# A change to a kernel

A Trainium2 kernel in raw Bass. Each change is traced through the code before it is run; then its result is given, and at the end why.

## The inputs

The reference program's inputs, by name, type and shape:

~~~text
x: float32 [4, 512, 512]
ctx_2048: float32 [4, 64, 512]
mask_BxS2_ik0: int32 [4, 64]
mask_BxS2_bf1: bool [4, 64]
L0_xattn_ln1_scale: float32 [512]
L0_xattn_ln1_offset: float32 [512]
L0_xattn_wq1: float32 [512, 2048]
L0_xattn_bq1: float32 [2048]
L0_xattn_wk1: float32 [512, 2048]
L0_xattn_bk1: float32 [2048]
L0_xattn_wv1: float32 [512, 2048]
L0_xattn_bv1: float32 [2048]
L0_xattn_wo1: float32 [2048, 512]
L0_xattn_bo1: float32 [512]
L0_xattn_bias_k1: float32 [1, 1, 16, 128]
L0_xattn_bias_v1: float32 [1, 1, 16, 128]
L0_xattn_ln2_scale: float32 [512]
L0_xattn_ln2_offset: float32 [512]
L0_xattn_wq2: float32 [512, 2048]
L0_xattn_bq2: float32 [2048]
L0_xattn_wk2: float32 [512, 2048]
L0_xattn_bk2: float32 [2048]
L0_xattn_wv2: float32 [512, 2048]
L0_xattn_bv2: float32 [2048]
L0_xattn_wo2: float32 [2048, 512]
L0_xattn_bo2: float32 [512]
L0_xattn_bias_k2: float32 [1, 1, 16, 128]
L0_xattn_bias_v2: float32 [1, 1, 16, 128]
L0_xattn_ln_mlp_scale: float32 [512]
L0_xattn_ln_mlp_offset: float32 [512]
L0_xattn_w_fc1: float32 [512, 2048]
L0_xattn_b_fc1: float32 [2048]
L0_xattn_w_fc2: float32 [2048, 512]
L0_xattn_b_fc2: float32 [512]
L1_xattn_w_q: float32 [512, 512]
L1_xattn_w_k: float32 [512, 512]
L1_xattn_w_v: float32 [512, 512]
L1_xattn_w_o: float32 [512, 512]
L1_xattn_alpha: float32 []
L2_xattn_q_w: float32 [512, 512]
L2_xattn_q_b: float32 [512]
L2_xattn_kv_w: float32 [512, 1024]
L2_xattn_kv_b: float32 [1024]
L2_xattn_out_w: float32 [512, 512]
L2_xattn_out_b: float32 [512]
L2_xattn_postnorm_w: float32 [512]
L2_xattn_mlp_w1: float32 [512, 2048]
L2_xattn_mlp_b1: float32 [2048]
L2_xattn_mlp_w2: float32 [2048, 512]
L2_xattn_mlp_b2: float32 [512]
L3_xattn_ln1_w: float32 [512]
L3_xattn_ln1_b: float32 [512]
L3_xattn_q_w: float32 [512, 512]
L3_xattn_q_b: float32 [512]
L3_xattn_k_w: float32 [512, 512]
L3_xattn_k_b: float32 [512]
L3_xattn_v_w: float32 [512, 512]
L3_xattn_v_b: float32 [512]
L3_xattn_cproj_w: float32 [512, 512]
L3_xattn_cproj_b: float32 [512]
L3_xattn_ln2_w: float32 [512]
L3_xattn_ln2_b: float32 [512]
L3_xattn_fc_w: float32 [512, 2048]
L3_xattn_fc_b: float32 [2048]
L3_xattn_proj_w: float32 [2048, 512]
L3_xattn_proj_b: float32 [512]
~~~

## The kernel

This version passes the check below. Parts that the changes do not touch are left out, as marked.

~~~python
from contextlib import ExitStack
import concourse.bass as bass
from concourse import mybir
F32 = mybir.dt.float32
F32R = mybir.dt.float32r
I32 = mybir.dt.int32
U8 = mybir.dt.uint8
ALU = mybir.AluOpType
ACT = mybir.ActivationFunctionType
AX = mybir.AxisListType
P = 128
B = 4
S = 512
C = 64
D = 512
KT = D // P
TOK = B * S
TILES = TOK // P
TPB = S // P
CTOK = B * C
F = 2048
FB = F // D
H = 16
HK0 = 128
HG = 4
HD = D // H
BLOCKS = {}
def _count_blocks():
    at = 0
# ... lines 30 to 55 left out
class Net:
    def __init__(self, nc, ctx, dram):
        self.nc, self.ctx, self.dram, self.stage_sems = nc, ctx, dram, []
        self.x = self.sbuf("x", [P, TILES, D], F32)
        self.ctx_f = self.sbuf("ctx_f", [P, KT, CTOK], F32)
        self.ident = self.sbuf("ident", [P, P], F32)
        self.columns = self.sbuf("columns", [P, N_COLUMNS], F32)
    def sbuf(self, name, shape, dt, ctx=None):
        return (ctx or self.ctx).enter_context(self.nc.sbuf_tensor(name, shape, dt))
# ... lines 65 to 74 left out
        at = COLUMNS[name] + j
        return self.columns[:, at:at + 1]
    def row_broadcast(self, name):
        return self.dram["rows"][ROWS[name]:ROWS[name] + 1, :].to_broadcast([P, D])
# ... lines 79 to 85 left out
def load_stage(n):
    nc = n.nc
    with ExitStack() as mem:
# ... lines 89 to 91 left out
        ident_ready, ctx_turned, ctx_ready = n.sem("ident_ready"), n.sem("ctx_turned"), n.sem("ctx_ready")
# ... lines 93 to 113 left out
        def _(dve):
            dve.wait_ge(ctx_turned, 1)
            dve.tensor_copy(n.ctx_f[:, :, :], turned[:, :, 0:CTOK]).then_inc(ctx_ready, 1)
            dve.wait_ge(ctx_ready, 1)
def normalise_stage(n, tag, src, scale, offset, kind, eps, parts=None, plain=None, first_block=None, src_dram=None, preload=()):
    nc = n.nc
    RING = 2 * KT
    with ExitStack() as mem:
        rows = n.sbuf(f"{tag}_rows", [P, 2, TPB, D], F32, mem)
# ... lines 123 to 127 left out
        scaled = n.sbuf(f"{tag}_scaled", [P, RING if parts else 1, D], F32, mem)
# ... lines 129 to 132 left out
        rows_ready, tile_turned = n.sem(f"{tag}_rows_ready"), n.sem(f"{tag}_turned_ready")
# ... lines 134 to 159 left out
        def _(dve):
# ... lines 161 to 166 left out
            def rows_of(c):
# ... lines 168 to 170 left out
                if kind == "none":
                    if c >= 2:
                        dve.wait_ge(tile_turned, KT * (c - 1))
                    for j in range(TPB):
                        last = dve.tensor_copy(rows[:, half, j, :], src[:, c * TPB + j, :])
                    last.then_inc(rows_ready, 1)
# ... lines 177 to 181 left out
                if kind == "rms":
                    link(dve.tensor_tensor(second[:, half, :], mean_var[:, half, :, 0], mean_var[:, half, :, 0], ALU.mult))
                    link(dve.tensor_tensor(second[:, half, :], second[:, half, :], mean_var[:, half, :, 1], ALU.add))
                    dve.tensor_scalar(second[:, half, :], second[:, half, :], eps, None, ALU.add).then_inc(variance_ready, 1)
                else:
                    dve.tensor_scalar(second[:, half, :], mean_var[:, half, :, 1], eps, None, ALU.add).then_inc(variance_ready, 1)
            def scale_rows(c):
# ... lines 189 to 193 left out
                for j in range(TPB):
                    if kind == "rms":
                        last = dve.tensor_scalar(rows[:, half, j, :], src[:, c * TPB + j, :], inverse[:, half, j:j + 1],
                                                 None, ALU.mult)
                    else:
                        last = dve.tensor_scalar(rows[:, half, j, :], src[:, c * TPB + j, :], mean_var[:, half, j, 0:1],
                                                 inverse[:, half, j:j + 1], ALU.subtract, ALU.mult)
                last.then_inc(rows_ready, 1)
            def split(c):
                hi, lo = parts
                for k in range(KT):
                    i = c * KT + k
                    here = slice(c * S, (c + 1) * S)
                    dve.wait_ge(scaled_ready, i + 1)
                    dve.tensor_tensor(lo[:, k, here], scaled[:, i % RING, :], hi[:, k, here].bitcast(F32),
# ... lines 209 to 222 left out
        def _(pe):
            for c in range(B):
                pe.wait_ge(rows_ready, c + 1)
                for k in range(KT):
                    if c >= 2:
                        pe.wait_ge(scaled_ready, (c - 2) * KT + k + 1)
                    for j in range(TPB):
                        last = pe.transpose(turned[:, c % 2, k, j * P:(j + 1) * P], rows[:, c % 2, j, k * P:(k + 1) * P],
# ... lines 231 to 233 left out
        def _(act):
# ... lines 235 to 237 left out
            def turned_out(c):
                for k in range(KT):
                    i = c * KT + k
                    act.wait_ge(tile_turned, i + 1)
                    here = slice(c * S, (c + 1) * S)
                    outs = [plain[:, k, here]] if plain is not None else [parts[0][:, k, here], scaled[:, i % RING, :]]
                    if parts and i >= RING:
                        act.wait_ge(split_done, i - RING + 1)
# ... lines 246 to 255 left out
def add_bias(n, pool, row, added):
    for t in range(TILES):
        pool.tensor_tensor(n.x[:, t, :], n.x[:, t, :], row[:, :], ALU.add).then_inc(added, 1)
def l0_attention_stage(n, tag, norm, blocks, bias_row):
    nc = n.nc
    K1 = C + 1
    W = HG * K1
# ... lines 263 to 265 left out
    with ExitStack() as mem:
# ... lines 267 to 269 left out
        values = n.sbuf(f"{tag}_values", [P, HG, CTOK], F32, mem)
# ... lines 271 to 287 left out
        probs_hi, probs_lo = (n.sbuf(f"{tag}_probs_T_{w}", [P, 2, HG // 2, S], F32R, mem) for w in ("hi", "lo"))
# ... lines 289 to 292 left out
        turned = n.psum(f"{tag}_turned", [P, 2, S], mem)
        added = n.psum(f"{tag}_added", [P, 2, D], mem)
        scratch = n.dram[f"{tag}_scratch"]
        s = {k: n.sem(f"{tag}_{k}") for k in (
            "wk_loaded", "wv_loaded", "wq_loaded", "wo_loaded", "biases_loaded", "learnt_zeroed", "bias_added",
            "prep_done", "prep_out", "logits_done", "logits_read", "shifted", "exped", "chain",
            "probs_ready", "turned_done", "turned_out", "turned_hi", "map_hi", "map_split", "out_done", "out_added", "learnt_stored", "learnt_p_stored", "learnt_loaded",
# ... lines 300 to 329 left out
        def _(pe):
            pe.sem_inc(s["turned_done"], 4)
            pe.sem_inc(s["out_done"], 8)
            def prepare(g):
# ... lines 334 to 340 left out
                for w, loaded in ((wk, "wk_loaded"), (wv, "wv_loaded")):
                    pe.wait_ge(s[loaded], 16 * (g + 1))
                    for h in range(HG):
                        out = bank()
                        for k in range(KT):
                            last = pe.matmul(out[:, 0:CTOK], w[:, k, h * P:(h + 1) * P], n.ctx_f[:, k, :],
# ... lines 347 to 351 left out
                for h in range(HG):
                    for t in range(CTOK // P):
                        out = bank()
                        pe.matmul(out, values[:, h, t * P:(t + 1) * P], wo[:, h, :], start=True, stop=True)\
# ... lines 356 to 380 left out
            def turn(g, b):
                pe.wait_ge(s["probs_ready"], g * B + b + 1)
                for pair in range(HG // 2):
                    pe.wait_ge(s["turned_out"], 2 * (g * B + b) + pair + 1)
                    for j in range(TPB):
                        last = pe.transpose(turned[:, pair, j * P:(j + 1) * P],
                                            probs[:, b % 2, j, 2 * pair:2 * pair + 2, :].rearrange("p h c -> p (h c)"),
                                            n.ident[:, :])
                    last.then_inc(s["turned_done"], 1)
            def out_tile(g, b, j):
# ... lines 391 to 394 left out
                pe.wait_ge(s["out_added"], TPB * (g * B + b) + j + 1)
                tokens = slice(j * P, (j + 1) * P)
                for pair in range(HG // 2):
                    last = product3(pe, added[:, j % 2, :],
                                    (probs_hi[:, b % 2, pair, tokens], probs_lo[:, b % 2, pair, tokens]),
                                    (map_hi[:, pair, b, :], map_lo[:, pair, b, :]), pair == 0, pair == HG // 2 - 1)
                last.then_inc(s["out_done"], 1)
# ... lines 402 to 427 left out
            for t in range(TILES):
                if t % TPB == 0:
                    pe.wait_ge(s["turned_out"], 2 * groups + t // TPB + 3)
                pe.wait_ge(s["out_added"], TPB * groups + t + 1)
                pe.matmul(added[:, t % 2, :], learnt_T[:, t, :], learnt_map[:, :], start=True, stop=True)\
                    .then_inc(s["out_done"], 1)
        @block.scalar
        def _(act):
# ... lines 436 to 440 left out
            def prepare(g):
# ... lines 442 to 457 left out
                for h in range(HG):
                    act.activation(values[:, h, :], bank()[:, 0:CTOK], ACT.Identity, bias=biases[:, 2, h:h + 1])\
                        .then_inc(s["prep_out"], 1)
                    i += 1
                for h in range(HG):
                    rows = slice(h % 2 * C, h % 2 * C + C)
                    for t in range(CTOK // P):
                        b = bank()
                        act.copy(whole_map[h // 2][rows, 2 * t, :], b[0:C, :])
                        act.copy(whole_map[h // 2][rows, 2 * t + 1, :], b[C:2 * C, :]).then_inc(s["prep_out"], 1)
# ... lines 468 to 481 left out
            def turned_copies(g, b):
                act.wait_ge(s["out_done"], TPB * (g * B + b) + 4)
                for pair in range(HG // 2):
                    act.wait_ge(s["turned_done"], 2 * (g * B + b) + pair + 5)
                    act.copy(probs_hi[:, b % 2, pair, :], turned[:, pair, :]).then_inc(s["turned_hi"], 1)
# ... lines 487 to 498 left out
            for first in (0, LOW, AGAIN):
                act.dma_start(learnt_raw[first:first + H, :], scratch).then_inc(s["learnt_loaded"], 16)
            act.wait_ge(s["out_done"], TPB * (H // HG) * B + 8)
# ... lines 502 to 506 left out
        def _(dve):
            dve.sem_inc(s["logits_read"], 1)
            dve.sem_inc(s["out_added"], 2)
            dve.sem_inc(s["learnt_p_stored"], 16)
            LINKS = 3
            def shift(g, b, between=lambda step: None):
                dve.wait_ge(s["logits_done"], g * B + b + 1)
                flat = soft[:, b % 2, :, :, :].rearrange("p t h c -> p t (h c)")
                add = query_bias[:, b, :, :].rearrange("p h c -> p (h c)").unsqueeze(1).to_broadcast([P, TPB, W])
                dve.tensor_tensor(flat, wide[:, :, 0:W], add, ALU.add).then_inc(s["logits_read"], 1)
                between(0)
                dve.wait_ge(s["logits_read"], g * B + b + 2)
                rows = soft[:, b % 2, :, :, :].rearrange("p t h c -> p (t h) c")
                dve.tensor_reduce(top[:, b % 2, :], rows, AX.X, ALU.max).then_inc(s["chain"], 1)
                between(1)
                dve.wait_ge(s["chain"], LINKS * (g * B + b) + 1)
                dve.tensor_tensor(rows, rows, top[:, b % 2, :].unsqueeze(2).to_broadcast([P, TPB * HG, K1]),
                                  ALU.subtract).then_inc(s["shifted"], 1)
            def normalise(g, b):
                rows = soft[:, b % 2, :, :, :].rearrange("p t h c -> p (t h) c")
                dve.wait_ge(s["exped"], g * B + b + 1)
                dve.tensor_reduce(total[:, b % 2, :], rows, AX.X, ALU.add).then_inc(s["chain"], 1)
# ... lines 529 to 534 left out
                dve.tensor_tensor(learnt_p[:, b * TPB:(b + 1) * TPB, :].rearrange("p t h -> p (t h)"), rows[:, :, C],
                                  inverse[:, b % 2, :], ALU.mult)
                dve.tensor_tensor(probs[:, b % 2, :, :, :].rearrange("p t h c -> p (t h) c"), rows[:, :, 0:C],
                                  inverse[:, b % 2, :].unsqueeze(2).to_broadcast([P, TPB * HG, C]),
                                  ALU.mult).then_inc(s["probs_ready"], 1)
            def split_map(g):
                for pair in range(HG // 2):
                    dve.wait_ge(s["prep_out"], g * PREP + MAPS + (pair + 1) * CTOK // C)
                    whole = whole_map[pair]
                    dve.tensor_copy(map_hi[:, pair, :, :], whole).then_inc(s["map_hi"], 1)
                    dve.wait_ge(s["map_hi"], g * (HG // 2) + pair + 1)
                    dve.tensor_tensor(map_lo[:, pair, :, :], whole, map_hi[:, pair, :, :].bitcast(F32), ALU.subtract)\
                        .then_inc(s["map_split"], 1)
            def split_probs(g, b):
                for pair in range(HG // 2):
                    dve.wait_ge(s["turned_hi"], 2 * (g * B + b) + pair + 1)
                    dve.tensor_tensor(probs_lo[:, b % 2, pair, :], turned[:, pair, :], probs_hi[:, b % 2, pair, :].bitcast(F32),
                                      ALU.subtract).then_inc(s["turned_out"], 1)
            def add_out(at, t):
                dve.wait_ge(s["bias_added"], t + 1)
                dve.wait_ge(s["out_done"], at + 9)
                dve.tensor_tensor(n.x[:, t, :], added[:, t % 2, :], n.x[:, t, :], ALU.add).then_inc(s["out_added"], 1)
            def add_outs(g, b, first, end):
                for j in range(first, end):
                    add_out(TPB * (g * B + b) + j, b * TPB + j)
            with dve.Fori(0, H // HG) as g:
                split_map(g)
                shift(g, 0)
                for b in range(B):
# ... lines 564 to 567 left out
                    elif b + 1 < B:
# ... lines 569 to 594 left out
def l1_attention_stage(n, tag, turned_x, weights, preload):
    nc = n.nc
    SCALE = float(D) ** -0.5
    with ExitStack() as mem:
# ... lines 599 to 601 left out
        values = n.sbuf(f"{tag}_values", [P, KT, CTOK], F32, mem)
# ... lines 603 to 607 left out
        probs_T = n.sbuf(f"{tag}_probs_T", [C, 2, S], F32, mem)
        work = n.psum(f"{tag}_work", [P, 2, 512], mem)
        score = n.psum(f"{tag}_score", [P, 2, TPB, 2 * C], mem)
        turned = n.psum(f"{tag}_turned", [P, 2, S], mem)
        added = n.psum(f"{tag}_added", [P, 2, D], mem)
        alpha_loaded, preloaded = n.sem(f"{tag}_alpha_loaded"), n.sem(f"{tag}_preloaded")
        s = {k: n.sem(f"{tag}_{k}") for k in ("prep_done", "prep_out", "logits_done", "chain", "shifted", "exped",
                                              "probs_ready", "turned_done", "turned_out", "out_done", "out_added")}
# ... lines 616 to 623 left out
        def _(pe):
# ... lines 625 to 629 left out
            for w in (wk, wv):
                for m in range(KT):
                    out = bank()
                    for k in range(KT):
                        last = pe.matmul(out[:, 0:CTOK], w[:, k, m * P:(m + 1) * P], n.ctx_f[:, k, :], start=k == 0, stop=k == KT - 1)
# ... lines 635 to 644 left out
            for b in range(B):
                out = bank()
                for k in range(KT):
                    last = pe.matmul(out[0:C, :], values[:, k, b * C:(b + 1) * C], wo[:, k, :], start=k == 0, stop=k == KT - 1)
# ... lines 649 to 661 left out
            for b in range(B):
# ... lines 663 to 671 left out
                for j in range(TPB):
                    t = b * TPB + j
                    if t >= 2:
                        pe.wait_ge(s["out_added"], t - 1)
                    pe.matmul(added[:, t % 2, :], probs_T[:, b % 2, j * P:(j + 1) * P], value_map[:, b, :], start=True, stop=True)\
                        .then_inc(s["out_done"], 1)
        @block.scalar
        def _(act):
            act.wait_ge(alpha_loaded, 16)
            for i in range(4 * KT):
                act.wait_ge(s["prep_done"], i + 1)
                if i < 3 * KT:
                    to = (keys, values, key_map)[i // KT]
# ... lines 685 to 688 left out
            for b in range(B):
# ... lines 690 to 692 left out
                if b >= 2:
                    act.wait_ge(s["out_done"], (b - 1) * TPB)
                act.copy(probs_T[:, b % 2, :], turned[0:C, b % 2, :]).then_inc(s["turned_out"], 1)
        @block.vector
        def _(dve):
            def softmax(b):
# ... lines 699 to 706 left out
                dve.tensor_reduce(total[:, u, :], soft[:, u, :, :], AX.X, ALU.add).then_inc(s["chain"], 1)
                dve.wait_ge(s["chain"], 3 * b + 2)
                dve.reciprocal(inverse[:, u, :], total[:, u, :]).then_inc(s["chain"], 1)
                dve.wait_ge(s["chain"], 3 * b + 3)
                if b >= 2:
                    dve.wait_ge(s["turned_done"], b - 1)
                dve.tensor_tensor(probs[:, u, :, :], soft[:, u, :, :], inverse[:, u, :].unsqueeze(2).to_broadcast([P, TPB, C]),
                                  ALU.mult).then_inc(s["probs_ready"], 1)
            softmax(0)
            for b in range(B):
                for j in range(TPB):
                    t = b * TPB + j
                    dve.wait_ge(s["out_done"], t + 1)
                    dve.tensor_tensor(n.x[:, t, :], added[:, t % 2, :], n.x[:, t, :], ALU.add).then_inc(s["out_added"], 1)
                if b + 1 < B:
                    softmax(b + 1)
def l2_attention_stage(n, tag, weights):
    nc = n.nc
    KEYS = S + C
    HALF = KEYS // 2
    CHUNKS = S // P + 1
    GROUPS = H // 4
    ALL = B * GROUPS
    TILES_OF = 4 * TPB
    RING = 3
    ROW, LAST = 96, 99
    INV = 1.0 / HD
    with ExitStack() as mem:
        wq, wk, wv, wo = weights
        bq_scaled = n.sbuf(f"{tag}_bq_scaled", [P, 16], F32, mem)
        bv_row, bo_row = n.sbuf(f"{tag}_bv_row", [P, D], F32, mem), n.sbuf(f"{tag}_bo_row", [P, D], F32, mem)
        keep = n.sbuf(f"{tag}_keep", [1, CTOK], I32, mem)
        mask = n.sbuf(f"{tag}_mask", [1, CTOK], F32R, mem)
        ones = n.sbuf(f"{tag}_ones", [P, HD], F32, mem)
        rows = n.sbuf(f"{tag}_rows", [P, TPB, D], F32, mem)
        source = n.sbuf(f"{tag}_source", [P, KT, KEYS], F32, mem)
        projected = n.sbuf(f"{tag}_projected", [P, 2, KEYS], F32, mem)
        q_parts = n.sbuf(f"{tag}_q_parts", [P, 2, 2, S], F32R, mem)
        k_parts = n.sbuf(f"{tag}_k_parts", [P, 2, 2, KEYS], F32R, mem)
        q_stack = n.sbuf(f"{tag}_q_stack", [P, 2, 4, S], F32R, mem)
        k_stack = n.sbuf(f"{tag}_k_stack", [P, 2, 4, KEYS], F32R, mem)
# ... lines 748 to 753 stand in the diff
        slot = n.psum(f"{tag}_slot", [P, 4, 512], mem)
        across = n.psum(f"{tag}_across", [P, 2, S], mem)
        gathered = n.psum(f"{tag}_gathered", [P, S], mem)
        totals = n.psum(f"{tag}_totals", [P, S], mem)
        stack_loaded = [[n.sem(f"{tag}_stack{a}_{j}_loaded") for j in range(4)] for a in range(2)]
        mask_loaded = [n.sem(f"{tag}_mask{a}_loaded") for a in range(2)]
# ... lines 760 to 766 stand in the diff
            return 16 * 6 * (g // 2 + 1)
        def turns(g):
            return g % GROUPS == 1 and g // GROUPS + 1 < B
        def tops_use(g):
            return sum(1 + 4 * CHUNKS + (KT if turns(h) else 0) for h in range(g))
        def across_use(g, c, j):
            return tops_use(g) + 1 + 4 * c + j + (c if turns(g) else 0)
        def turn_use(g, c):
            return across_use(g, c, 3) + 1
        def keys_of(c):
            return slice(c * P, min((c + 1) * P, KEYS))
        def height(c):
            return P if c < CHUNKS - 1 else C
        block = mem.enter_context(nc.Block())
        @block.sync
        def _(sp):
            def load_stack(g):
                a, b, m = g % 2, g // GROUPS, g % GROUPS
                sp.wait_ge(s["parts_ready"], g + 1)
                if g >= 2:
                    sp.wait_ge(s["across_done"], tops_use(g - 1))
                if m < 2:
                    sp.dma_start(k_stack[ROW:ROW + 1, a, :, S:KEYS].bitcast(F32),
                                 mask[:, b * C:(b + 1) * C].bitcast(F32).unsqueeze(1).to_broadcast([1, 4, C])).then_inc(mask_loaded[a], 16)
                for j in range(4):
                    mine = slice(32 * j, 32 * j + 32)
                    for c in range(3):
                        third = slice(32 * c, 32 * c + 32)
                        sp.dma_start(q_stack[third, a, j, :].bitcast(F32), q_parts[mine, a, c // 2, :].bitcast(F32)).then_inc(stack_loaded[a][j], 16)
                        sp.dma_start(k_stack[third, a, j, :].bitcast(F32), k_parts[mine, a, c % 2, :].bitcast(F32)).then_inc(stack_loaded[a][j], 16)
            sp.dma_start(keep[:, :], n.dram["keep_l2"]).then_inc(s["consts_loaded"], 16)
            sp.dma_start(bv_row[:, :], n.row_broadcast(f"{tag}_bv")).then_inc(s["consts_loaded"], 16)
            sp.dma_start(bo_row[:, :], n.row_broadcast(f"{tag}_bo")).then_inc(s["consts_loaded"], 16)
            sp.wait_ge(s["setup"], 2)
            sp.wait_ge(s["zeroed"], 5)
            load_stack(0)
            load_stack(1)
            for g in range(ALL):
                b = g // GROUPS
                if g + 2 < ALL:
                    load_stack(g + 2)
                if g % GROUPS == GROUPS - 1:
                    sp.wait_ge(s["out_added"], TPB * (b + 1))
                    sp.dma_start(n.dram["l2_rows"][:, b * TPB:(b + 1) * TPB, :], rows[:, :, :]).then_inc(s["rows_stored"], 16)
            sp.wait_ge(s["rows_stored"], 16 * B)
        @block.gpsimd
        def _(pool):
            pool.tensor_copy(source[:, :, S:KEYS], n.ctx_f[:, :, 0:C]).then_inc(s["ctx_ready"], 1)
            pool.wait_ge(s["ctx_ready"], 1)
            pool.memset(q_stack[ROW:ROW + 1, :, :, :].bitcast(F32), 1.0).then_inc(s["zeroed"], 1)
            pool.memset(k_stack[ROW:P, :, :, :].bitcast(F32), 1.0).then_inc(s["zeroed"], 1)
            pool.wait_ge(s["zeroed"], 2)
            pool.memset(k_stack[ROW:ROW + 1, :, :, :].bitcast(F32), 0.0).then_inc(s["zeroed"], 1)
            pool.wait_ge(s["zeroed"], 3)
            pool.memset(top_parts[:, :, :, :], 0.0).then_inc(s["zeroed"], 1)
            pool.wait_ge(s["zeroed"], 4)
# ... lines 823 to 835 stand in the diff
                for k in range(KT):
                    for j in range(TPB):
                        last = pe.transpose(slot[:, k, j * P:(j + 1) * P], n.x[:, j, k * P:(k + 1) * P], n.ident[:, :])
                    last.then_inc(s["input_turned"], 1)
            def turn_next(g, k):
                b, use = g // GROUPS + 1, turn_use(g, k)
                pe.wait_ge(s["across_read"], use - 1)
                for j in range(TPB):
                    last = pe.transpose(across[:, use % 2, j * P:(j + 1) * P], n.x[:, b * TPB + j, k * P:(k + 1) * P], n.ident[:, :])
                last.then_inc(s["across_done"], 1)
            def project_q(g, blocks=range(KT)):
                m = g % GROUPS
                for k in blocks:
                    if k == 0:
                        if g < GROUPS:
                            pe.wait_ge(s["source_ready"], 2)
                        else:
                            pe.wait_ge(s["across_read"], turn_use(GROUPS * (g // GROUPS) - 3, KT - 1) + 1)
                    last = pe.matmul(slot[:, 0, :], wq[:, k, m * P:(m + 1) * P], source[:, k, 0:S], start=k == 0, stop=k == KT - 1)
                    if k == KT - 1:
                        last.then_inc(s["q_done"], 1)
            def project_k(g):
                pe.wait_ge(s["ctx_ready"], g // GROUPS + 1)
                m = g % GROUPS
                for half in range(2):
                    for k in range(KT):
                        last = pe.matmul(slot[:, 2 + half, 0:HALF], wk[:, k, m * P:(m + 1) * P],
                                         source[:, k, half * HALF:(half + 1) * HALF], start=k == 0, stop=k == KT - 1)
                last.then_inc(s["k_done"], 1)
            def project_values(b, g):
                for c in range(CHUNKS):
                    if c == 1:
                        pe.wait_ge(s["q_out"], g + 1)
                    if c == 2:
                        pe.wait_ge(s["k_out"], g + 1)
                    if c == 4:
                        pe.wait_ge(s["values_out"], CHUNKS * b + 1)
                    for k in range(KT):
                        last = pe.matmul(slot[0:height(c), VALUE_BANK[c], :], source[:, k, keys_of(c)], wv[:, k, :],
                                         start=k == 0, stop=k == KT - 1)
                    last.then_inc(s["values_done"], 1)
            def project_out(b):
                pe.wait_ge(s["mixed_ready"], GROUPS * (b + 1))
                for t in range(TPB):
                    if b + 1 < B:
                        pe.wait_ge(s["values_out"], CHUNKS * (b + 1) + t + 2)
# ... lines 882 to 884 left out
                    last.then_inc(s["out_done"], 1)
            def logits(g, i):
                j, t, at = i // TPB, i % TPB, TILES_OF * g + i
                if t == 0:
                    pe.wait_ge(stack_loaded[g % 2][j], loaded(g))
                if i == 0:
                    pe.wait_ge(mask_loaded[g % 2], 16 * (g // GROUPS + 1))
                    pe.wait_ge(s["k_out"], min(g + 2, ALL))
                    if g == 0:
                        pe.wait_ge(s["values_out"], CHUNKS)
                    elif g % GROUPS == 1 and g > 1:
                        pe.wait_ge(s["values_out"], CHUNKS * (g // GROUPS + 1))
                        pe.wait_ge(s["out_added"], TPB * (g // GROUPS))
                if at >= 2:
                    pe.wait_ge(s["top_ready"], at - 1)
                for half in range(2):
                    last = pe.matmul(slot[:, 2 * (i % 2) + half, 0:HALF], q_stack[0:ROW + 1, g % 2, j, t * P:(t + 1) * P],
                                     k_stack[0:ROW + 1, g % 2, j, half * HALF:(half + 1) * HALF], start=True, stop=True)
                last.then_inc(s["logits_done"], 1)
            def turn_tops(g):
                use = tops_use(g)
                pe.wait_ge(s["top_split"], g + 1)
                if use:
                    pe.wait_ge(s["across_read"], use - 1)
                for t in range(TPB):
                    last = pe.transpose(across[:, use % 2, t * P:(t + 1) * P],
                                        top_parts[:, t, :, :].rearrange("p h c -> p (h c)"), n.ident[:, :])
                last.then_inc(s["across_done"], 1)
            def logits_across(g, c, j):
                use = across_use(g, c, j)
                pe.wait_ge(s["across_read"], use if c == 0 and j == 0 else use - 1)
                pe.matmul(across[0:height(c), use % 2, :], k_stack[0:LAST, g % 2, j, keys_of(c)], q_stack[0:LAST, g % 2, j, :],
                          start=True, stop=True).then_inc(s["across_done"], 1)
            def mix(g, c):
                m, tall = g % GROUPS, height(c)
                if c == 0:
                    pe.wait_ge(s["values_out"], CHUNKS * (g // GROUPS + 1))
                    pe.wait_ge(s["mixed_ready"], g)
                    pe.wait_ge(s["ones_ready"], 1)
# ... lines 924 to 935 stand in the diff
            pe.wait_ge(s["q_out"], 1)
            project_q(1)
            pe.wait_ge(s["k_out"], 1)
            project_k(1)
            project_values(0, 1)
            for i in range(TILES_OF):
                logits(0, i)
            pe.wait_ge(s["top_ready"], TILES_OF)
            turn_tops(0)
            project_q(2)
            project_k(2)
            for g in range(ALL):
                m, b = g % GROUPS, g // GROUPS
                for c in range(TPB):
                    for j in range(4):
                        logits_across(g, c, j)
                        if g + 1 < ALL:
                            logits(g + 1, TPB * c + j)
                    if turns(g):
                        turn_next(g, c)
                    if c:
                        mix(g, c - 1)
                if g + 3 < ALL:
                    pe.wait_ge(s["top_ready"], TILES_OF * (g + 2))
                for j in range(4):
                    logits_across(g, TPB, j)
                    if g + 3 < ALL:
                        project_q(g + 3, (j,))
                if g + 1 < ALL:
                    turn_tops(g + 1)
                mix(g, CHUNKS - 2)
                mix(g, CHUNKS - 1)
                if g + 3 < ALL:
                    project_k(g + 3)
                if m == GROUPS - 1:
                    if b + 1 < B:
                        project_values(b + 1, g + 3)
                    project_out(b)
        @block.scalar
        def _(act):
            act.mul(bq_scaled[:, 0:GROUPS], n.columns[:, COLUMNS[f"{tag}_bq"]:COLUMNS[f"{tag}_bq"] + GROUPS], INV).then_inc(s["setup"], 1)
            act.wait_ge(s["setup"], 2)
            def take_first():
                for half in range(2):
                    act.wait_ge(s["input_turned"], 2 * half + 2)
                    act.copy(source[:, 2 * half:2 * half + 2, 0:S], slot[:, 2 * half:2 * half + 2, :]).then_inc(s["source_ready"], 1)
            def take_next(g, k):
                use = turn_use(g, k)
                act.wait_ge(s["across_done"], use + 1)
                act.copy(source[:, k, 0:S], across[:, use % 2, :]).then_inc(s["across_read"], 1)
            def take_projections(g):
                m = g % GROUPS
                act.wait_ge(s["q_done"], g + 1)
                if g:
                    act.wait_ge(s["parts_ready"], g)
                act.activation(projected[:, 0, 0:S], slot[:, 0, :], ACT.Identity, bias=bq_scaled[:, m:m + 1], scale=INV)\
                    .then_inc(s["q_out"], 1)
                act.wait_ge(s["k_done"], g + 1)
                act.activation(projected[:, 1, :].rearrange("p (a k) -> p a k", a=2), slot[:, 2:4, 0:HALF], ACT.Identity,
                               bias=n.col(f"{tag}_bk", m)).then_inc(s["k_out"], 1)
            def take_tops(g):
                use = tops_use(g)
                act.wait_ge(s["across_done"], use + 1)
                for j in range(4):
                    last = act.copy(q_stack[ROW:LAST, g % 2, j, :], across[32 * j:32 * j + LAST - ROW, use % 2, :])
                last.then_inc(s["across_read"], 1)
# ... lines 1002 to 1007 stand in the diff
                    act.activation(weighed[0:height(c), (CHUNKS * g + c) % RING, j, :], across[0:height(c), use % 2, :], ACT.Exp)\
                        .then_inc(s["across_read"], 1)
            take_first()
            take_projections(0)
            take_projections(1)
            take_tops(0)
            take_projections(2)
            for g in range(ALL):
                for c in range(CHUNKS):
                    exps(g, c)
                    if turns(g) and c < KT:
                        take_next(g, c)
                if g + 1 < ALL:
                    take_tops(g + 1)
                if g + 3 < ALL:
                    take_projections(g + 3)
        @block.vector
        def _(dve):
            dve.wait_ge(s["consts_loaded"], 16 * 3)
            dve.tensor_scalar(mask[:, :], keep[:, :], 0.0, -1e30, ALU.is_equal, ALU.mult).then_inc(s["setup"], 1)
            dve.wait_ge(s["zeroed"], 5)
            def split(g):
                a = g % 2
                dve.wait_ge(s["k_out"], g + 1)
                if g >= 2:
                    for j in range(4):
                        dve.wait_ge(stack_loaded[a][j], loaded(g - 2))
                dve.tensor_copy(q_parts[:, a, 0, :], projected[:, 0, 0:S])
                dve.tensor_copy(k_parts[:, a, 0, :], projected[:, 1, :]).then_inc(s["parts_high"], 1)
                dve.wait_ge(s["parts_high"], g + 1)
                dve.tensor_tensor(q_parts[:, a, 1, :], projected[:, 0, 0:S], q_parts[:, a, 0, :].bitcast(F32), ALU.subtract)
                dve.tensor_tensor(k_parts[:, a, 1, :], projected[:, 1, :], k_parts[:, a, 0, :].bitcast(F32), ALU.subtract)\
                    .then_inc(s["parts_ready"], 1)
            def take_values(b):
                for c in range(CHUNKS):
                    dve.wait_ge(s["values_done"], CHUNKS * b + c + 1)
                    dve.tensor_tensor(values[0:height(c), c, :], slot[0:height(c), VALUE_BANK[c], :], bv_row[0:height(c), :], ALU.add)\
                        .then_inc(s["values_out"], 1)
# ... lines 1046 to 1057 left out
            def normalise(g):
                m, b = g % GROUPS, g // GROUPS
                dve.wait_ge(s["mix_done"], CHUNKS * (g + 1))
                dve.reciprocal(inverse[:, :], totals[:, :]).then_inc(s["inverse_ready"], 1)
                dve.wait_ge(s["inverse_ready"], g + 1)
                if b and m == 0:
                    dve.wait_ge(s["out_done"], TPB * b)
                dve.tensor_tensor(mixed[:, m, :], gathered[:, :], inverse[:, :], ALU.mult).then_inc(s["mixed_ready"], 1)
            def add_out(b):
                dve.wait_ge(s["rows_ready"], TPB * (b + 1))
                for t in range(TPB):
                    dve.wait_ge(s["out_done"], TPB * b + t + 1)
                    dve.tensor_tensor(rows[:, t, :], slot[:, OUT_BANK[t], :], rows[:, t, :], ALU.add).then_inc(s["out_added"], 1)
# ... lines 1071 to 1077 left out
            for g in range(ALL):
                m, b = g % GROUPS, g // GROUPS
                if g + 1 < ALL:
# ... lines 1081 to 1084 left out
                if g + 3 < ALL:
# ... lines 1086 to 1090 left out
def l3_attention_stage(n, tag, norm, weights, bias_row):
    nc = n.nc
    SCALE = float(HD) ** -0.5
    LEAST = -3.4028234663852886e38
    GROUPS, PAIRS = H // 4, H // 2
    PREP = GROUPS + B
    with ExitStack() as mem:
# ... lines 1098 to 1106 left out
        values = n.sbuf(f"{tag}_values", [P, PAIRS, P], F32, mem)
        queries = n.sbuf(f"{tag}_queries", [P, GROUPS, S], F32, mem)
        probs = n.sbuf(f"{tag}_probs", [P, TPB, H, C], F32, mem)
        top, total, inverse = (n.sbuf(f"{tag}_{w}", [P, TPB, H], F32, mem) for w in ("top", "total", "inverse"))
        probs_T = n.sbuf(f"{tag}_probs_T", [P, PAIRS, S], F32, mem)
        mixed = n.sbuf(f"{tag}_mixed", [P, GROUPS, S], F32, mem)
        rows = n.sbuf(f"{tag}_rows", [P, TPB, D], F32, mem)
        work = n.psum(f"{tag}_work", [P, 2, 512], mem)
        score = n.psum(f"{tag}_score", [P, 2, H * C], mem)
        turned = n.psum(f"{tag}_turned", [P, 2, S], mem)
        s = {k: n.sem(f"{tag}_{k}") for k in (
            "bv_loaded", "keep_loaded", "zeroed", "bias_added", "mask_ready", "prep_done", "prep_read", "least_b_loaded", "values_loaded",
            "rows_loaded", "rows_stored", "work_done", "work_read", "logits_done", "logits_read", "chain", "shifted",
# ... lines 1120 to 1123 left out
        def _(sp):
# ... lines 1125 to 1131 left out
            def load_values(b):
                sp.dma_start(values[:, :, :], all_values[:, bass.ds(b, 1), :, :]).then_inc(s["values_loaded"], 16)
            def batch(b, more):
                x_b = n.x[:, bass.ds(sp.snap(b * TPB) if more else b * TPB, TPB), :]
                sp.wait_ge(s["rows_stored"], 16 * b + 16)
                sp.dma_start(rows[:, :, :], x_b).then_inc(s["rows_loaded"], 16)
# ... lines 1138 to 1144 left out
                sp.dma_start(x_b, rows[:, :, :]).then_inc(s["rows_stored"], 16)
# ... lines 1146 to 1150 left out
            sp.wait_ge(s["rows_stored"], 16 * B + 16)
# ... lines 1152 to 1158 left out
        def _(pe):
            pe.sem_inc(s["projected_done"], TPB)
            i = 0
            for m in range(GROUPS):
                if i >= 2:
                    pe.wait_ge(s["prep_read"], 4 * (i - 1))
                for k in range(KT):
                    last = pe.matmul(work[:, i % 2, 0:CTOK], wk[:, k, m * P:(m + 1) * P], n.ctx_f[:, k, :], start=k == 0, stop=k == KT - 1)
                last.then_inc(s["prep_done"], 1)
                i += 1
            for b in range(B):
                pe.wait_ge(s["prep_read"], 4 * (i - 1) if i - 2 < GROUPS else 4 * GROUPS + 2 * (i - 1 - GROUPS))
                for k in range(KT):
                    last = pe.matmul(work[0:C, i % 2, :], n.ctx_f[:, k, b * C:(b + 1) * C], wv[:, k, :], start=k == 0, stop=k == KT - 1)
# ... lines 1173 to 1175 left out
            def queries_of(b, at, added):
                for m in range(GROUPS):
# ... lines 1178 to 1180 left out
                    for k in range(KT):
                        last = pe.matmul(work[:, m % 2, :], wq[:, k, m * P:(m + 1) * P], norm[:, k, bass.ds(b * S, S)],
# ... lines 1183 to 1192 left out
            def turn(b, pair):
                if pair == 0:
                    pe.wait_ge(s["probs_ready"], (b + 1) * TPB)
                pe.wait_ge(s["turned_out"], b * PAIRS + pair + 1)
                for t in range(TPB):
                    last = pe.transpose(turned[:, pair % 2, t * P:(t + 1) * P],
                                        probs[:, t, 2 * pair:2 * pair + 2, :].rearrange("p h c -> p (h c)"), n.ident[:, :])
                last.then_inc(s["turned_done"], 1)
            def mix(b, m, at):
# ... lines 1202 to 1205 left out
                for half in range(2):
                    last = pe.matmul(work[:, m % 2, :], values[:, 2 * m + half, :], probs_T[:, 2 * m + half, :],
# ... lines 1208 to 1239 left out
        def _(act):
# ... lines 1241 to 1254 left out
            def batch(b, more):
# ... lines 1256 to 1261 left out
                for m in range(GROUPS):
                    for half in range(2):
                        pair = 2 * m + half
                        act.wait_ge(s["turned_done"], b * PAIRS + pair + 1)
                        act.copy(probs_T[:, pair, :], turned[:, half, :]).then_inc(s["turned_out"], 1)
# ... lines 1267 to 1274 left out
        def _(dve):
            dve.sem_inc(s["logits_read"], 2)
            dve.sem_inc(s["rows_added"], 2 + TPB)
            dve.sem_inc(s["rows_stored"], 16)
# ... lines 1279 to 1281 left out
            dve.tensor_scalar(keep[:, :], dropped[:, :], -1.0, 1.0, ALU.mult, ALU.add).then_inc(s["chain"], 1)
# ... lines 1283 to 1285 left out
            for m in range(GROUPS):
                dve.wait_ge(s["prep_done"], m + 1)
                for j in range(4):
                    mine = slice(32 * j, 32 * j + 32)
                    dve.scalar_tensor_tensor(keys[mine, m, :, j, :], work[mine, m % 2, 0:CTOK].rearrange("p (b c) -> p b c", b=B),
                                             n.col(f"{tag}_bk", m)[mine, :], keep[mine, :].rearrange("p (b c) -> p b c", b=B),
                                             ALU.add, ALU.mult).then_inc(s["prep_read"], 1)
            dve.wait_ge(s["bv_loaded"], 16)
            for b in range(B):
                dve.wait_ge(s["prep_done"], GROUPS + b + 1)
                for odd in range(2):
                    pick = "p (a c o d) -> p a c o d"
                    out = all_values[odd * C:(odd + 1) * C, b, :, :].rearrange("p (a c) n -> p a (c n)", c=2)
                    source = work[0:C, (GROUPS + b) % 2, :].rearrange(pick, a=4, c=2, o=2)
                    bias = bv_row[0:C, :].rearrange(pick, a=4, c=2, o=2)
                    for c in range(2):
                        at = c * P + (2 * c + odd) * HD
                        instruction = dve.tensor_tensor(out[:, :, at:at + HD], source[:, :, c, odd, :], bias[:, :, c, odd, :],
                                                        ALU.add)
# ... lines 1305 to 1307 left out
            def shift(b, t):
# ... lines 1309 to 1312 left out
                dve.tensor_tensor(probs[:, t, :, :], score[:, u, :].rearrange("p (h c) -> p h c", h=H),
                                  least_b[:, :].unsqueeze(1).to_broadcast([P, H, C]), ALU.add).then_inc(s["logits_read"], 1)
# ... lines 1315 to 1319 left out
            def normalise(b, t):
                before = min(3 * t + 2, 3 * TPB - 2)
                dve.wait_ge(s["exped"], b * TPB + t + 1)
                dve.tensor_reduce(total[:, t, :], probs[:, t, :, :], AX.X, ALU.add).then_inc(s["chain"], 1)
# ... lines 1324 to 1328 left out
            def add(b, t):
# ... lines 1330 to 1332 left out
                dve.tensor_tensor(rows[:, t, :], work[:, t % 2, :], rows[:, t, :], ALU.add).then_inc(s["rows_added"], 1)
# ... lines 1334 to 1342 left out
            with dve.Fori(0, B - 1) as b:
                softmax(b + 1, lambda t: add(b, t))
            for t in range(TPB):
                add(B - 1, t)
def mlp_stage(n, tag, scale, offset, row, first, second, bias, activation, kind="layer", eps=1e-5, src_dram=None, out_dram=None):
    nc = n.nc
    with ExitStack() as mem:
# ... lines 1350 to 1354 left out
        hh, hl = (n.sbuf(f"{tag}_{w}", [P, 2, KT, S], F32R, mem) for w in ("hh", "hl"))
        hidden = n.sbuf(f"{tag}_hidden", [P, 2, S], F32, mem)
        rows = n.sbuf(f"{tag}_rows", [P, 2, TPB, D], F32, mem)
# ... lines 1358 to 1361 left out
        up, down = n.psum(f"{tag}_up", [P, KT, S], mem), n.psum(f"{tag}_down", [P, TPB, D], mem)
# ... lines 1363 to 1365 left out
        rows_ready, tile_turned = n.sem(f"{tag}_rows_ready"), n.sem(f"{tag}_turned")
# ... lines 1367 to 1378 left out
        def _(sp):
            def load_rows(c):
                sp.dma_start(rows[:, c % 2, :, :], src_dram[:, c * TPB:(c + 1) * TPB, :]).then_inc(rows_loaded[c], 16)
# ... lines 1382 to 1384 left out
            sp.dma_start(raw1[:, :, :], n.block(first, 0)).then_inc(raw1_loaded, 16)
# ... lines 1386 to 1391 left out
            for f in range(1, FB):
                sp.wait_ge(w1_ready, f)
                sp.dma_start(raw1[:, :, :], n.block(first, f)).then_inc(raw1_loaded, 16)
# ... lines 1395 to 1402 left out
        def _(pool):
# ... lines 1404 to 1413 left out
            for t in range(TILES):
                pool.tensor_tensor(n.x[:, t, :], n.x[:, t, :], bias_row[:, :], ALU.add).then_inc(bias_added, 1)
        @block.tensor
        def _(pe):
            def turn(c):
                pe.wait_ge(rows_ready, c + 1)
                for k in range(KT):
                    if c >= 2:
                        pe.wait_ge(low_ready, (c - 1) * KT + k + 1)
                    for j in range(TPB):
                        last = pe.transpose(turned_bank(c, k)[:, j * P:(j + 1) * P], rows[:, c % 2, j, k * P:(k + 1) * P], n.ident[:, :])
                    last.then_inc(tile_turned, 1)
            def ups(f, c, blocks=range(KT)):
                for m in blocks:
# ... lines 1428 to 1433 left out
                    for k in range(KT):
                        last = product3(pe, up[:, m, :],
                                        (w1h[:, k, m * P:(m + 1) * P], w1l[:, k, m * P:(m + 1) * P]),
                                        (norm_hi[:, k, c * S:(c + 1) * S], norm_lo[:, k, c * S:(c + 1) * S]),
# ... lines 1438 to 1473 left out
        def _(act):
# ... lines 1475 to 1477 left out
            def turned_out(c):
                affine = {"scale": n.col(scale, 0), "bias": n.col(offset, 0) if offset else 0.0}
                for k in range(KT):
# ... lines 1481 to 1484 left out
                    act.activation(norm_hi[:, k, c * S:(c + 1) * S], turned_bank(c, k), ACT.Identity, **affine)
# ... lines 1486 to 1511 left out
        def _(dve):
# ... lines 1513 to 1518 left out
            def source(c, j):
                return rows[:, c % 2, j, :] if src_dram is not None else n.x[:, c * TPB + j, :]
            def moments(c):
                if src_dram is not None:
                    dve.wait_ge(rows_loaded[c], 16)
                for j in range(TPB):
                    link(dve.bn_stats(stats[:, c, j, :], source(c, j)), j == TPB - 1)
                for j in range(TPB):
                    link(dve.bn_aggr(mean_var[:, c, j, :], stats[:, c, j, :]), j == TPB - 1)
                if kind == "rms":
                    link(dve.tensor_tensor(second_moment[:, c, :], mean_var[:, c, :, 0], mean_var[:, c, :, 0], ALU.mult))
                    link(dve.tensor_tensor(second_moment[:, c, :], second_moment[:, c, :], mean_var[:, c, :, 1], ALU.add))
                    dve.tensor_scalar(second_moment[:, c, :], second_moment[:, c, :], eps, None, ALU.add).then_inc(variance_ready, 1)
                else:
                    dve.tensor_scalar(second_moment[:, c, :], mean_var[:, c, :, 1], eps, None, ALU.add).then_inc(variance_ready, 1)
            def scale_rows(c):
# ... lines 1535 to 1538 left out
                for j in range(TPB):
                    if kind == "rms":
                        last = dve.tensor_scalar(rows[:, c % 2, j, :], source(c, j), inverse[:, c, j:j + 1], None, ALU.mult)
                    else:
                        last = dve.tensor_scalar(rows[:, c % 2, j, :], source(c, j), mean_var[:, c, j, 0:1],
                                                 inverse[:, c, j:j + 1], ALU.subtract, ALU.mult)
                last.then_inc(rows_ready, 1)
            def lows(c):
                for k in range(KT):
                    here = slice(c * S, (c + 1) * S)
# ... lines 1549 to 1571 left out
            def add_downs(f, c):
                for j in range(TPB):
# ... lines 1574 to 1577 left out
                    dve.tensor_tensor(n.x[:, t, :], down[:, j, :], n.x[:, t, :], ALU.add).then_inc(down_added, 1)
# ... lines 1579 to 1654 left out
def kernel(**inputs):
# ... lines 1656 to 1679 left out
    rows = _np.stack([a[l0 + "bo1"], a[l0 + "bo2"], a[l0 + "b_fc2"], a[l2 + "kv_b"][1::2], a[l2 + "out_b"],
                      a[l2 + "mlp_b2"], a[l3 + "v_b"], a[l3 + "cproj_b"], a[l3 + "proj_b"]])
    arrays = {
        "x": _np.ascontiguousarray(a["x"].reshape(TOK, D)), "ctx": _np.ascontiguousarray(a["ctx_2048"].reshape(CTOK, D)),
        "weights": weights, "columns": columns, "rows": rows,
# ... lines 1685 to 1696 left out
    return r.results[0]["out_0"].reshape(B, S, D)
~~~

## The check

Each version is built for the chip and then run in the instruction-level simulator with its race detector on. The run must end, and the outputs must be finite and agree with the reference within bounds. A version can fail by a data race, a semaphore race, a deadlock, NaN or inf, wrong values, a read of memory that it has not written, or a refusal by the build. The simulator fills memory that was never written with NaN and refuses most reads of bytes that still belong to an earlier tile. The race detector takes semaphore waits and drains, with what follows from them, as order. Queue order serves between TensorE's matmuls and transposes, except in the row-tile case below; on another engine it does not order a compute instruction's write after an earlier compute instruction's read, whatever the distance. It also counts as data races, when nothing orders them, two engines on one PSUM bank and 32-partition quadrant, reads included; two matmuls from different row tiles of one tiling mode into one bank and quadrant; and two Pool instructions in which different Q7 cores both read or both write the same 16 partitions, the cores being counted from each operand's start partition. A wait on an engine's compute instruction covers its earlier compute instructions. Most reads of SBUF or PSUM bytes last written under another tensor's name are refused, padding included.

## Change 1, to the kernel above

~~~diff
--- before.py
+++ after.py
@@ -748,6 +748,7 @@
         values = n.sbuf(f"{tag}_values", [P, CHUNKS, D], F32, mem)
         mixed = n.sbuf(f"{tag}_mixed", [P, GROUPS, S], F32, mem)
         weighed = n.sbuf(f"{tag}_weighed", [P, RING, 4, S], F32, mem)
+        paired = n.sbuf(f"{tag}_paired", [P, 4, S], F32, mem)
         top = n.sbuf(f"{tag}_top", [P, TPB, 4], F32, mem)
         top_parts = n.sbuf(f"{tag}_top_parts", [P, TPB, 4, 32], F32, mem)
         inverse = n.sbuf(f"{tag}_inverse", [P, S], F32, mem)
@@ -760,7 +761,7 @@
         s = {k: n.sem(f"{tag}_{k}") for k in (
             "consts_loaded", "setup", "zeroed", "ones_ready", "input_turned", "source_ready", "ctx_ready", "q_done", "k_done", "q_out",
             "k_out", "parts_high", "parts_ready", "logits_done", "top_ready", "top_high", "top_split", "across_done", "across_read",
-            "values_done", "values_out", "mix_done", "inverse_ready", "mixed_ready", "out_done", "out_added", "rows_ready", "rows_stored")}
+            "values_done", "values_out", "mix_done", "inverse_ready", "mixed_ready", "out_done", "out_added", "pair_summed", "rows_ready", "rows_stored")}
         VALUE_BANK = (1, 0, 2, 3, 1)
         OUT_BANK = (0, 2, 3, 1)
         def loaded(g):
@@ -823,13 +824,25 @@
             pool.memset(top_parts[:, :, :, 0:1], 1.0).then_inc(s["zeroed"], 1)
             pool.memset(ones[:, :], 1.0).then_inc(s["ones_ready"], 1)
             pool.wait_ge(s["consts_loaded"], 16 * 3)
-            for b in range(B):
-                if b:
-                    pool.wait_ge(s["k_done"], GROUPS * b)
-                    pool.tensor_copy(source[:, :, S:KEYS], n.ctx_f[:, :, b * C:(b + 1) * C]).then_inc(s["ctx_ready"], 1)
-                    pool.wait_ge(s["rows_stored"], 16 * b)
-                for t in range(TPB):
-                    pool.tensor_tensor(rows[:, t, :], n.x[:, b * TPB + t, :], bo_row[:, :], ALU.add).then_inc(s["rows_ready"], 1)
+            def add_pair(g, pair):
+                first = CHUNKS * g + 2 * pair
+                pool.wait_ge(s["across_read"], across_use(g, 2 * pair + 1, 3) + 1)
+                if g or pair:
+                    pool.wait_ge(s["mix_done"], CHUNKS * g + 3 if pair else CHUNKS * g)
+                pool.tensor_tensor(paired[:, :, :], weighed[:, first % RING, :, :], weighed[:, (first + 1) % RING, :, :], ALU.add)\
+                    .then_inc(s["pair_summed"], 1)
+            for g in range(ALL):
+                b = g // GROUPS
+                add_pair(g, 0)
+                if turns(g):
+                    pool.wait_ge(s["k_done"], GROUPS * (b + 1))
+                    pool.tensor_copy(source[:, :, S:KEYS], n.ctx_f[:, :, (b + 1) * C:(b + 2) * C]).then_inc(s["ctx_ready"], 1)
+                add_pair(g, 1)
+                if g % GROUPS == 0:
+                    if b:
+                        pool.wait_ge(s["rows_stored"], 16 * b)
+                    for t in range(TPB):
+                        pool.tensor_tensor(rows[:, t, :], n.x[:, b * TPB + t, :], bo_row[:, :], ALU.add).then_inc(s["rows_ready"], 1)
         @block.tensor
         def _(pe):
             def turn_first():
@@ -924,12 +937,19 @@
                 pe.wait_ge(s["across_read"], across_use(g, c, 3) + 1)
                 for j in range(4):
                     at = (4 * m + j) * HD
-                    pe.matmul(gathered[32 * j:32 * j + 32, :], values[0:tall, c, at:at + HD],
+                    last = pe.matmul(gathered[32 * j:32 * j + 32, :], values[0:tall, c, at:at + HD],
                               weighed[0:tall, (CHUNKS * g + c) % RING, j, :], start=c == 0, stop=c == CHUNKS - 1)
-                for j in range(4):
-                    last = pe.matmul(totals[32 * j:32 * j + 32, :], ones[0:tall, :],
-                                     weighed[0:tall, (CHUNKS * g + c) % RING, j, :], start=c == 0, stop=c == CHUNKS - 1)
-                last.then_inc(s["mix_done"], 1)
+                    if j == 3 and c in (0, 1, 3):
+                        last.then_inc(s["mix_done"], 1)
+                if c in (2, 4):
+                    pe.wait_ge(s["pair_summed"], 2 * g + c // 2)
+                    for j in range(4):
+                        last = pe.matmul(totals[32 * j:32 * j + 32, :], ones[:, :], paired[:, j, :], start=c == 2, stop=False)
+                    if c == 4:
+                        for j in range(4):
+                            last = pe.matmul(totals[32 * j:32 * j + 32, :], ones[0:tall, :],
+                                             weighed[0:tall, (CHUNKS * g + c) % RING, j, :], start=False, stop=True)
+                    last.then_inc(s["mix_done"], 1)
             turn_first()
             project_q(0)
             project_k(0)
@@ -1002,6 +1022,10 @@
             def exps(g, c):
                 if CHUNKS * g + c >= RING:
                     act.wait_ge(s["mix_done"], CHUNKS * g + c - RING + 1)
+                if c == 3 or c == 4:
+                    act.wait_ge(s["pair_summed"], 2 * g + 1)
+                elif g:
+                    act.wait_ge(s["pair_summed"], 2 * g)
                 for j in range(4):
                     use = across_use(g, c, j)
                     act.wait_ge(s["across_done"], use + 1)
~~~

### Trace

1. Hunks in order.
   - `paired` [P,4,512] F32 is added, 8192 bytes per partition.
   - One semaphore, `pair_summed`, is added.
   - The Pool program now loops over g = 0..15. `add_pair` sums two `weighed` slots into `paired`, and the `source` context copy and the `rows` sums move inside the loop.
   - `mix` moves its `mix_done` increments and computes `totals` (one PSUM bank) from `paired` at c = 2 and 4, plus the direct chunk 4.
   - `exps` gains waits on `pair_summed`.

2. Space. Does `paired` fit?
   - Resident: x 32768, ctx_f 4096, ident 512. Four weights of assumed [P,KT,D] add 32768, giving 70144.
   - bq_scaled 64, two bias rows 4096, keep and mask 2048, ones 128: 76480.
   - rows 8192, source 9216, projected 4608: 98496.
   - q_parts 8192, k_parts 9216, q_stack 16384, k_stack 18432: 150720.
   - values 10240, mixed 8192, weighed 24576, paired 8192: 201920.
   - top 64, top_parts 2048, inverse 2048: 206080, plus `columns`, whose width is left out.
   - The Trainium skill's SBUF page gives about 208 KiB usable. That leaves about 6,700 bytes before `columns`. The weight allocation is in omitted lines, so this is an estimate that fits.

3. Legality. `pool.tensor_tensor(paired[:, :, :], weighed[...], weighed[...], ALU.add)` has three SBUF F32 operands on 128 partitions with identical [4,512] free shapes. No PSUM operand reaches Pool. Every operand starts at partition 0, so each Q7 core stays on its own 16 partitions. The new matmuls take `ones[:, :]` [128,32] and `paired[:, j, :]` [128,512], with output [32,512] in one bank. All are F32, as the replaced ones were.

4. Who writes `weighed` before Pool reads it? Pair 0 reads chunks 0 and 1, pair 1 reads chunks 2 and 3. All have height 128, so the 64-row chunk 4 is never paired.
   - `pool.wait_ge(s["across_read"], across_use(g, 2 * pair + 1, 3) + 1)` counts through the last exp of the second chunk.
   - For g = 0, pair 0: tops_use(0) = 0, across_use(0,1,3) = 8, so the wait is 9: one `take_tops` and eight exps.
   - ACT alone increments this semaphore, and the wait covers its earlier instructions. The read is ordered.

5. May ACT overwrite a slot that Pool still reads? Chunk index n = 5g+c replaces n−3.
   - c = 3 and 4 replace chunks 0 and 1 of g: wait 2g+1, the count of `add_pair(g,0)`.
   - c = 0 and 1 replace chunks 2 and 3 of g−1: wait 2g, the count of `add_pair(g-1,1)`.
   - c = 2 replaces chunk 4 of g−1, which only PE reads; `mix_done` 5g covers it.
   - Trip g = 7, c = 0: n = 35 takes slot 2 from n = 32 (g = 6, chunk 2), and the wait is 14 = 2·6+2. It agrees.

6. `mix_done` counts. c = 0, 1, 3 increment on gathered j = 3; c = 2 and 4 increment once after the totals. That is five per group, as before. At c = 0 and 1 the increment no longer covers a totals read of `weighed`, but the deferred read is Pool's, covered in step 5. At c = 4 the increment follows both totals loops, so `normalise` at 5(g+1) sees finished sums.

7. Can `paired` be overwritten early?
   - Pair 1 of g waits `mix_done` 5g+3, reached after the c = 2 totals matmuls.
   - Pair 0 of g > 0 waits 5g, reached after c = 4 of g−1.
   - PE reads after `pe.wait_ge(s["pair_summed"], 2 * g + c // 2)`: 2g+1 at c = 2 and 2g+2 at c = 4. The write, read, write chain is closed by waits.

8. Accumulation. `start=c == 2` is the first totals matmul for each j. The skill's PSUM page says the clearing covers the bank × the written quadrants, so the four j outputs at 32j do not clear one another. c = 4 adds paired chunks 2+3, then chunk 4 over 64 rows with `stop=True`. The result is the sum of all five chunks. Could the new start overwrite totals before DVE reads them? `mix(g,0)` waits `mixed_ready` g; that increment follows the reciprocal on DVE, and c = 2 is later on PE.
   The K = 128 and K = 64 matmuls into one totals quadrant are of different tile heights, and they follow each other on PE's queue, whose order the skill states for matmul completion. The gathered bank makes the same K = 128 to K = 64 step.

9. Does PE at `mix(g,2)` wait on something behind it? It needs `add_pair(g,0)`, which needs `exps(g,1)` and `mix_done` 5g. The across matmuls of c = 1 are issued two trips earlier, and group g−1 is finished. `exps(g,3)` needs `mix_done` 5g+1 from `mix(g,0)`, issued after the c = 1 matmuls, and the same pair. `exps(g,4)` needs 5g+2 from `mix(g,1)`, issued before the c = 3 matmuls. `mix(g,4)` needs `add_pair(g,1)`: `exps(g,3)` and `mix_done` 5g+3, both earlier. `exps(g+1,0)` waits 2g+2, the same event. No cycle among the three.

10. Could the moved context copy block Pool? At g = 1 it waits `k_done` 4, met by `project_k(3)`, which PE issues at the end of iteration 0. At g = 5 it waits 8, met by `project_k(7)` at the end of iteration 4. PE needs the copy at `project_k(4)`, end of iteration 1, waiting `ctx_ready` 2. Pool reaches it after `add_pair(1,0)`, which `mix(1,2)` already required. Readers of the old context: `project_values(b)` precedes `project_k(4b+3)` on PE, so `k_done` covers them. The last turn is g = 9, writing slice b = 3; g = 13 does not turn.

11. Could `rows_stored` block `add_pair(4b+1,0)` for ever? At g = 4, after `add_pair(4,1)`, Pool waits 16. SP stores batch 0 in its trip 3, after `load_stack(5)` and `out_added` 4. PE itself waits for `out_added` 4 in `logits(5,0)`, just after `logits_across(4,0,0)`, before anything `add_pair(4,0)` needs. `load_stack(5)` needs `parts_ready` 6 and the across matmuls of group 3, both earlier work. So the store needs no later Pool instruction. `add_out(0)` needs `rows_ready` 4, given in Pool trip 0. The DVE loop is partly left out, but its printed waits on Pool are only these and `zeroed`. The last trip has g = 12 waiting 48, by the same chain.

12. Are `rows` and `source` otherwise ordered? `rows` is rewritten after its store completes. `bo_row` is read after `consts_loaded` 48, still waited before the loop. `source` columns S:KEYS are disjoint from ACT's 0:S. The neighbouring Pool instructions write different tensors. `ones` is covered by the `ones_ready` wait at c = 0.

13. Weighing. No printed line gives a fault. The riskiest new access is Pool's late read of a `weighed` slot against ACT's reuse, closed by `act.wait_ge(s["pair_summed"], 2 * g)` and its 2g+1 partner. The remaining doubt is SBUF space, where unprinted allocations could consume about 6 KiB, and the left-out DVE order. The forecast is a pass.

Verdict before the run: it passes the check (chance of passing: 85 in 100).

### Result

The version passed the check. It also gave the right result on a Trainium2 chip.

## Why change 1 passed

A near version deadlocked:

~~~text
DeadlockException: Deadlock detected!
simulate(): machine quiescent with 40 timeline(s) still parked — deadlock:
  core 0 I-10820: parked on SemWait { wait: SyncWait { sync_type: semaphore, id: 120, ant_name: Some("l2_k_out"), wait_mode: sem_ge_imm, wait_value: Some(5), wait_reg: None }, receive_overhead_ns: 11 }
  core 0 I-6441: parked on SemWait { wait: SyncWait { sync_type: semaphore, id: 122, ant_name: Some("l2_parts_ready"), wait_mode: sem_ge_imm, wait_value: Some(5), wait_reg: None }, receive_overhead_ns: 0 }
[cut]
~~~

From that version to this one:

~~~diff
--- before.py
+++ after.py
@@ -835,8 +835,7 @@
                 b = g // GROUPS
                 add_pair(g, 0)
-                if g % GROUPS == 0:
-                    if b:
-                        pool.wait_ge(s["k_done"], GROUPS * b)
-                        pool.tensor_copy(source[:, :, S:KEYS], n.ctx_f[:, :, b * C:(b + 1) * C]).then_inc(s["ctx_ready"], 1)
+                if turns(g):
+                    pool.wait_ge(s["k_done"], GROUPS * (b + 1))
+                    pool.tensor_copy(source[:, :, S:KEYS], n.ctx_f[:, :, (b + 1) * C:(b + 2) * C]).then_inc(s["ctx_ready"], 1)
                 add_pair(g, 1)
                 if g % GROUPS == 0:
~~~

The likeliest place to break is the refill of the context columns of `source`, because Pool now does it among work that waits for later attention groups. At the end of PE iteration 1, `project_k(4)` waits for `ctx_ready` 2.

The passing version does the copy under `if turns(g):`, so in Pool trip 1, after `add_pair(1, 0)`. That pair needs group 1's exps of chunks 0 and 1 and `mix_done` 5 from group 0, and its result is already required by `mix(1, 2)`, which precedes `project_k(4)` on PE. The copy's own wait, `k_done` 4, is met by `project_k(3)` at the end of iteration 0. Trips 5 and 9 repeat this.

The near version copied in trip 4, after `add_pair(4, 0)`, which needs group 4's exps. PE stood at `project_k(4)` and never reached group 2's `logits_across` matmuls, so Pool was likely parked already at `add_pair(2, 0)`. The message fits: `l2_k_out` at 5 is likely `split(4)`, since `logits(3, 0)` comes in a later PE iteration; `l2_parts_ready` at 5 fits `load_stack(4)`. The message names no engine.

The deciding rule comes from the code: a Pool step that PE waits for must not follow, in Pool's program, a wait for work that PE issues later. The old Pool loop had no pair sums before the copy, which protected it there.

The trace in hindsight. The forecast was right. Step 10 decided it: `ctx_ready` 2 comes in trip 1, and `k_done` 4 and 8 come from `project_k(3)` and `project_k(7)`; all recount.

Step 12 is false in "The neighbouring Pool instructions write different tensors": outside trips 1, 5 and 9, `add_pair(g, 0)` and `add_pair(g, 1)` are adjacent and both write `paired`. The `mix_done` wait of 5g+3 separates them, as step 7 found.

Step 11 is false in "before anything `add_pair(4,0)` needs": `logits_across(4, 0, 0)` is issued before that wait and is needed; the last one needed, c = 1, j = 3, comes after it.

Step 2 assumed the weight sizes and lacked `columns`; step 11 lacked part of the DVE loop. The pass settles both doubts.

To carry over. When work that waits for later groups is added to an engine's loop, check for every other step of that loop which trip its consumer needs it in. Here the context copy had to come in a trip whose waits precede `project_k` on PE.
